# A change to a kernel

A Trainium2 kernel in raw Bass for eight cores. Each change is traced through the code before it is run; then its result is given, and at the end why.

## The inputs

From the reference program:

~~~python
kernel_name = 'mk_adaln_d1_jaxref_r4_36fe0e'
_drawn_inputs = setup_inputs
def setup_inputs(seed: int=0):
    np.random.seed(seed)
    _w = jnp.asarray
    def _L0_attn_setup():
        import jax, jax.numpy as jnp
        import numpy as np
        B, S, H_DIM = (2, 512, 512)
        N_HEADS, D_HEAD = (16, 128)
        key = jax.random.key(seed)
        k1, k2, k3 = jax.random.split(key, 3)
        x = jax.random.normal(k1, (B, S, H_DIM), dtype=jnp.float32)
        w_qkv = jax.random.normal(k2, (H_DIM, 3 * N_HEADS * D_HEAD), dtype=jnp.float32) * 0.02
        w_o = jax.random.normal(k3, (N_HEADS * D_HEAD, H_DIM), dtype=jnp.float32) * 0.02
        return {'x': x, 'w_qkv': w_qkv, 'w_o': w_o}
    _L0_attn_in = _L0_attn_setup()
    def _L0_ffn_setup():
        import jax, jax.numpy as jnp
        import numpy as np
        DIM = 512
        HID = 1408
        ZERO_POINT = 128.0
        def _qlinear(x, wq, scale):
            W = (wq.astype(jnp.float32) - ZERO_POINT) * scale[:, None]
            return jnp.einsum('bsd,hd->bsh', x, W)
        key = jax.random.key(seed)
        ks = jax.random.split(key, 7)
        B, S = (4, 512)
        sg = jax.random.uniform(ks[1], (HID,)) * (0.02 / np.sqrt(DIM)) + 0.0001
        su = jax.random.uniform(ks[3], (HID,)) * (0.02 / np.sqrt(DIM)) + 0.0001
        sd = jax.random.uniform(ks[5], (DIM,)) * (0.02 / np.sqrt(HID)) + 0.0001
        return {'x': jax.random.normal(ks[0], (B, S, DIM), dtype=jnp.float32), 'wq_gate': jax.random.randint(ks[2], (HID, DIM), 0, 64, dtype=jnp.int32), 's_gate': sg, 'wq_up': jax.random.randint(ks[4], (HID, DIM), 0, 64, dtype=jnp.int32), 's_up': su, 'wq_down': jax.random.randint(ks[6], (DIM, HID), 0, 64, dtype=jnp.int32), 's_down': sd}
    _L0_ffn_in = _L0_ffn_setup()
    _L0_c = _w((lambda *s: np.random.randn(*s).astype(np.float32) * 0.05)(8, 512))
    _L0_wmod = _w((lambda *s: np.random.randn(*s).astype(np.float32) * 0.05)(512, 6 * 512) * 512 ** (-0.5))
    _d = {'L0_attn_x': _L0_attn_in['x'], 'L0_attn_w_qkv': _L0_attn_in['w_qkv'], 'L0_attn_w_o': _L0_attn_in['w_o'], 'L0_ffn_wq_gate': _L0_ffn_in['wq_gate'], 'L0_ffn_s_gate': _L0_ffn_in['s_gate'], 'L0_ffn_wq_up': _L0_ffn_in['wq_up'], 'L0_ffn_s_up': _L0_ffn_in['s_up'], 'L0_ffn_wq_down': _L0_ffn_in['wq_down'], 'L0_ffn_s_down': _L0_ffn_in['s_down'], 'L0_c': _L0_c, 'L0_wmod': _L0_wmod}
    _x0 = _d['L0_attn_x']
    _d['L0_attn_x'] = jax.random.normal(jax.random.fold_in(jax.random.key(seed), 1), (8, 512, 512), dtype=_x0.dtype)
    del _x0
    return _d
def setup_inputs(seed=0):
    import zlib
    import numpy as np
    out = dict(_drawn_inputs(seed))
    spreads = {}
    factors = {'L0_ffn_s_gate': 8.0, 'L0_ffn_s_up': 8.0, 'L0_ffn_s_down': 8.0}
    for name, (base, spread) in spreads.items():
        noise = np.random.default_rng([zlib.crc32(name.encode()), seed]).standard_normal(out[name].shape)
        drawn = base * np.exp(spread * noise) if base else spread * noise
        out[name] = jnp.asarray(drawn.astype(out[name].dtype))
    for name, factor in factors.items():
        out[name] = (out[name] * factor).astype(out[name].dtype)
    return out
~~~

## The kernel

This version passes the check below. Parts that the changes do not touch are left out, as marked.

~~~python
import concourse.bass as bass
from concourse import mybir
from contextlib import ExitStack
B, S, D = 8, 512, 512
HEADS, DH = 16, 128
HID = 1408
P = 128
KT = D // P
ST = S // P
HT = HID // P
HALF = S // 2
GROUP = 4
SLOTS = 2 * GROUP
LAST = HEADS - 1
RAW = 4
ZERO_POINT = 128.0
EPS = 1e-5
NARROW = 2.0 ** 24
SCALE = float(DH) ** -0.5
RSQRT_SEED = float(0x5F1FFFF9)
RSQRT_A, RSQRT_B = 0.703952253, 2.38924456
HALLEY = 0.375 * RSQRT_A
WARM_UP = 32
HI, LO = 0, 1
SHIFT, SCALE1 = 0, 1
DVE_COLS = {2: 0, 3: 1}
POOL_COL = (1, SCALE1)
ROW_GA, ROW_SB, ROW_CB, ROW_GB = range(4)
GATE_A, GATE_B = 0, 1
BANK_K, BANK_QV, BANK_E, BANK_SUM = 4, 5, 6, 7
BANK_WIDE = 4
AHEAD = 4
PIECES = [(t, slice(0, D)) for t in range(ST - 1)] + [(ST - 1, slice(0, D // 2)), (ST - 1, slice(D // 2, D))]
POOL_ADDS, DVE_ADDS = (0, 1, 3), (2, 4)
WO_IN_UNIT = {2: [0, 1], 3: [2, 3], **{u: [u] for u in range(4, LAST - 1)}, LAST - 1: [LAST - 1, LAST]}
PART_UNIT = {ROW_GA: 0, ROW_SB: 4, ROW_CB: 6, ROW_GB: 8}
PART_OF = {u: r for r, u in PART_UNIT.items()}
PROJECTED = LAST - 1 - GROUP
FIRST_CHECK = 4
CHECKED = [HT - 1 - c for c in range(HT)]
def adaln_block(nc, x, wqkv, wo, wffn, scale_gate, scale_up, scale_down, c, wmod_cols, wmod_rows, out):
    f32, f32r, i32 = mybir.dt.float32, mybir.dt.float32r, mybir.dt.int32
    ALU, ACT, AX = mybir.AluOpType, mybir.ActivationFunctionType, mybir.AxisListType
    ctx = ExitStack()
    with ctx:
        def sb(name, shape, dt):
            return ctx.enter_context(nc.sbuf_tensor(name, shape, dt))
        def sem(name):
            return ctx.enter_context(nc.semaphore(name))
        def as_f32(ap):
            return ap.bitcast(f32)
        res = sb("res", [P, ST, D], f32)
# ... lines 53 to 58 left out
        wo_hl = sb("wo_hl", [P, SLOTS, 2, D], f32r)
        wqkv_raw = sb("wqkv_raw", [P, 2, 3, KT, DH], f32)
        w_hl = sb("w_hl", [P, 2, 2, 3 * D], f32r)
        wo_raw = sb("wo_raw", [P, 2, D], f32)
        prob_sum = sb("prob_sum", [P, S], f32)
        sum_hl = sb("sum_hl", [P, 2, S], f32r)
        v_raw = sb("v_raw", [P, S], f32)
# ... lines 66 to 69 left out
        gates = sb("gates", [P, 2, D], f32)
# ... lines 71 to 98 left out
        hid_hl = v_hl
        down = hF
        part, gate_sign = silu[:, 0, :], silu[:, 1, :]
        cols_part = {k: gate_sign[:, n * 2 * P:(n + 1) * 2 * P] for n, k in enumerate(DVE_COLS)}
        raw = w_int[:, :].rearrange("p (r n) -> p r n", r=RAW)
        staged = as_f32(w_int[:, :])
        cols_in = staged[:, 0:2 * KT * D].rearrange("p (k j a m) -> p k j a m", k=KT, j=KT, a=2)
        row_in = [staged[:, 2 * KT * D:3 * KT * D].rearrange("p (j n) -> p j n", j=KT), hF, hF, hF]
        ps = [ctx.enter_context(nc.psum_tensor(f"bank{i}", [P, 512], f32)) for i in range(8)]
# ... lines 108 to 111 left out
        d_wqk = [sem(f"d_wqk{i}") for i in range(2)]
        d_wv = [sem(f"d_wv{i}") for i in range(2)]
        d_w0 = [sem(f"d_w0_{a}") for a in "qkv"]
        d_wo = [sem(f"d_wo{i}") for i in range(2)]
        d_int = [sem(f"d_int{i}") for i in range(RAW)]
        d_out = [sem(f"d_out{t}") for t in range(ST)]
        s_const, s_ones, s_cs = sem("s_const"), sem("s_ones"), sem("s_cs")
        s_colpart, s_colpool, s_cols, s_mod1 = sem("s_colpart"), sem("s_colpool"), sem("s_cols"), sem("s_mod1")
        s_part, s_parthi, s_partlo, s_row, s_guard, s_rowdone = (sem("s_part"), sem("s_parthi"), sem("s_partlo"),
# ... lines 121 to 124 left out
        s_wqkhi, s_wqklo, s_wvhi, s_wvlo = sem("s_wqkhi"), sem("s_wqklo"), sem("s_wvhi"), sem("s_wvlo")
        s_wogate, s_wohi, s_wolo = sem("s_wogate"), sem("s_wohi"), sem("s_wolo")
# ... lines 127 to 134 left out
        s_guhi, s_gulo, s_dhi, s_dlo = sem("s_guhi"), sem("s_gulo"), sem("s_dhi"), sem("s_dlo")
        s_gate, s_up, s_silu, s_hid, s_hidhi, s_hidlo = (sem("s_gate"), sem("s_up"), sem("s_silu"), sem("s_hid"),
                                                         sem("s_hidhi"), sem("s_hidlo"))
        s_down, s_total, s_gated = sem("s_down"), sem("s_total"), sem("s_gated")
        s_fin_dve, s_fin_pool = sem("s_fin_dve"), sem("s_fin_pool")
        x_v = x.rearrange("(t p) d -> t p d", p=P)
        out_v = out.rearrange("(t p) d -> t p d", p=P)
        block = ctx.enter_context(nc.Block())
        DVE_LO = [(1, 2, 3), (0, 3), (0, 2, 3)]
        POOL_LO = [[k for k in range(KT) if k not in ks] for ks in DVE_LO]
        def item(which, k):
            return KT * which + k
        def int_loads(tile):
            checked = sum(1 for t in CHECKED if t % RAW == tile % RAW)
            return checked + (0 if tile < RAW else tile // RAW)
        def e_done(group):
            return ST * (group + 1)
        def ffn_weights(t, part_, p):
            if t % AHEAD < 2:
                return w_hl[:, t % AHEAD, p, part_ * D:(part_ + 1) * D]
            if t % AHEAD == 2:
                return (q_hl, k_hl, sum_hl)[part_][:, p, :]
            return wo_hl[:, part_, p, :]
        def bank_v(h):
            return BANK_QV if h else BANK_E
        def gate_bank(t):
            return 2 * (t - 2) if t in (2, 3) else 4 + t % 2
        def up_bank(t):
            return 2 * (t - 2) + 1 if t in (2, 3) else 6 + t % 2
        def banks_before(t):
            return t - 4 if t < 6 else t - 2
        def transposed(half, k):
            if half == 0:
                return ps[k // 2][:, k % 2 * HALF:(k % 2 + 1) * HALF]
            return ps[4 + k][:, HALF:S]
        @block.sync
        def _(sp):
            def load_w0(a):
                sp.dma_start(wqkv_raw[:, 0, a, :, :], wqkv[0, :, a, :, :]).then_inc(d_w0[a], 16)
            def load_wqk(h):
                if h >= 2:
                    sp.wait_ge(s_wqklo, 2 * (h - 1))
                sp.dma_start(wqkv_raw[:, h % 2, 0:2, :, :], wqkv[h, :, 0:2, :, :]).then_inc(d_wqk[h % 2], 16)
            def load_wv(h):
                if h >= 2:
                    sp.wait_ge(s_wvlo, h - 1)
                sp.dma_start(wqkv_raw[:, h % 2, 2, :, :], wqkv[h, :, 2, :, :]).then_inc(d_wv[h % 2], 16)
            def load_wo(h):
                sp.dma_start(wo_raw[:, h % 2, :], wo[h * DH:(h + 1) * DH, :]).then_inc(d_wo[h % 2], 16)
            def load_int(tile):
                sp.dma_start(raw[:, tile % RAW, :], wffn[tile, :, :]).then_inc(d_int[tile % RAW], 16)
            def load_row(r):
                sp.dma_start(row_in[r][:, :, :], wmod_rows[r, :, :, :]).then_inc(d_row[r], 16)
            sp.dma_start(cT[:, :], c).then_inc(d_c, 16)
            for t in range(ST):
                sp.dma_start(res[:, t, :], x_v[t, :, :]).then_inc(d_x[t], 16)
            for k in range(KT):
                sp.dma_start(cols_in[:, k, :, :, :], wmod_cols[k, :, :, :, :]).then_inc(d_cols[k], 16)
                if k == 2:
                    load_w0(0)
# ... lines 195 to 198 left out
            load_wv(1)
            sp.dma_start(sg_col[:, :], scale_gate).then_inc(d_scale, 16)
            sp.dma_start(su_col[:, :], scale_up).then_inc(d_scale, 16)
            sp.dma_start(sd_row[:, :], scale_down.partition_broadcast(P)).then_inc(d_scale, 16)
            load_wo(0)
            load_wo(1)
            load_wqk(2)
            load_wv(2)
            load_wqk(3)
            sp.wait_ge(s_hlo_dve, len(DVE_LO[0]))
            sp.wait_ge(s_hlo_pool, len(POOL_LO[0]))
            load_row(ROW_SB)
            for u in range(HEADS):
# ... lines 212 to 215 left out
                if u in PART_OF and ROW_SB <= PART_OF[u] < ROW_GB:
                    sp.wait_ge(s_part, KT * (PART_OF[u] + 1))
                    load_row(PART_OF[u] + 1)
                if u == FIRST_CHECK - 1:
                    sp.wait_ge(s_cols, KT)
                    sp.wait_ge(s_part, KT)
                    for n in range(RAW):
                        load_int(CHECKED[n])
                n = u - FIRST_CHECK + RAW
                if RAW <= n < HT:
                    sp.wait_ge(s_square, n - RAW + 1)
                    load_int(CHECKED[n])
                for h in WO_IN_UNIT.get(u, []):
                    if h + 2 < HEADS:
                        sp.wait_ge(s_wolo, h + 1)
                        load_wo(h + 2)
            for t in range(RAW, HT):
                sp.wait_ge(s_guhi, 2 * (t - RAW + 1))
                sp.wait_ge(s_dhi, t - RAW + 1)
                sp.wait_ge(s_gulo, 2 * (t - RAW + 1))
                sp.wait_ge(s_dlo, t - RAW + 1)
                load_int(t)
            for t in range(ST):
                for n, (tile, cols) in enumerate(PIECES):
                    if tile == t and n in POOL_ADDS:
                        sp.wait_ge(s_fin_pool, POOL_ADDS.index(n) + 1)
                    elif tile == t:
                        sp.wait_ge(s_fin_dve, DVE_ADDS.index(n) + 1)
                sp.dma_start(out_v[t, :, :], res[:, t, :]).then_inc(d_out[t], 16)
            for t in range(ST):
                sp.wait_ge(d_out[t], 16)
        @block.gpsimd
        def _(pool):
            pool.memset(ones[:, :], 1.0).then_inc(s_const, 1)
            pool.memset(neg_zero[:, :], -ZERO_POINT).then_inc(s_const, 1)
            pool.memset(shift_scale0[:, SHIFT:SHIFT + 1], 0.0).then_inc(s_const, 1)
            pool.memset(shift_scale0[:, SCALE1:SCALE1 + 1], 1.0).then_inc(s_const, 1)
            pool.memset(ident[:, :], 0.0).then_inc(s_const, 1)
            pool.wait_ge(s_const, 5)
            pool.affine_select(out=ident[:, :], in_=ident[:, :], compare_op=ALU.not_equal, fill=1.0, base=0,
                               pattern=[[-1, P]], channel_multiplier=1).then_inc(s_const, 1)
            def split_part(h, a):
                cols = slice(a * D, (a + 1) * D)
                return pool.tensor_tensor(w_hl[:, h % 2, LO, cols],
                                          wqkv_raw[:, h % 2, a, :, :].rearrange("p k n -> p (k n)"),
                                          as_f32(w_hl[:, h % 2, HI, cols]), ALU.subtract)
            def split_wqk(h, parts=(0, 1)):
                for a in parts:
                    pool.wait_ge(s_wqkhi, 2 * h + a + 1)
                    split_part(h, a).then_inc(s_wqklo, 1)
            def split_wv(h):
                pool.wait_ge(s_wvhi, h + 1)
                split_part(h, 2).then_inc(s_wvlo, 1)
            def gate_wo(h):
                pool.wait_ge(s_rowdone, 1)
                pool.wait_ge(d_wo[h % 2], 16 * (h // 2 + 1))
                pool.tensor_tensor(wo_raw[:, h % 2, :], wo_raw[:, h % 2, :], gates[:, GATE_A, :], ALU.mult).then_inc(s_wogate, 1)
            def split_wo(h):
                pool.wait_ge(s_wohi, h + 1)
                pool.tensor_tensor(wo_hl[:, h % SLOTS, LO, :], wo_raw[:, h % 2, :], as_f32(wo_hl[:, h % SLOTS, HI, :]),
                                   ALU.subtract).then_inc(s_wolo, 1)
            def split_h(which, cols):
                for k in POOL_LO[which]:
                    pool.wait_ge(s_hhi, item(which, k) + 1)
                    pool.tensor_tensor(hT_hl[:, LO, k, cols], hF[:, k, cols], as_f32(hT_hl[:, HI, k, cols]),
                                       ALU.subtract).then_inc(s_hlo_pool, 1)
            k, a = POOL_COL
            pool.wait_ge(d_cols[k], 16)
            pool.wait_ge(s_cs, 1)
            pool.tensor_tensor(part.rearrange("p (j m) -> p j m", j=KT), cols_in[:, k, :, a, :],
                               cS[:, :].unsqueeze(2).broadcast_to([P, KT, P]), ALU.mult).then_inc(s_colpool, 1)
            for n, half in enumerate((2 * P, P)):
                pool.wait_ge(s_colpool, n + 1)
                pool.tensor_tensor(part[:, 0:half], part[:, 0:half], part[:, half:2 * half], ALU.add).then_inc(s_colpool, 1)
            split_wqk(0, [0])
            split_h(0, slice(0, S))
# ... lines 292 to 294 left out
            for u in range(LAST):
# ... lines 296 to 300 left out
                if u + 1 < HEADS:
                    split_wv(u + 1)
                pool.wait_ge(s_sumhi, u + 1)
                pool.tensor_tensor(sum_hl[:, LO, :], prob_sum[:, :], as_f32(sum_hl[:, HI, :]), ALU.subtract).then_inc(s_sumlo, 1)
                for h in heads:
# ... lines 306 to 316 left out
        def _(act):
# ... lines 318 to 321 left out
            act.wait_ge(s_const, 6)
            act.activation(ones_r[:, :], ident[:, :], ACT.Copy, scale=0.0, bias=1.0).then_inc(s_ones, 1)
            def w0_hi(a):
                act.wait_ge(d_w0[a], 16)
                act.activation(w_hl[:, 0, HI, a * D:(a + 1) * D], wqkv_raw[:, 0, a, :, :].rearrange("p k n -> p (k n)"),
                               ACT.Copy).then_inc(s_wvhi if a == 2 else s_wqkhi, 1)
            def wqk_hi(h):
                act.wait_ge(d_wqk[h % 2], 16 * ((h + 1) // 2))
                if h >= 2:
                    act.wait_ge(s_k, h - 1)
                act.activation(w_hl[:, h % 2, HI, 0:2 * D],
                               wqkv_raw[:, h % 2, 0:2, :, :].rearrange("p a k n -> p (a k n)"), ACT.Copy).then_inc(s_wqkhi, 2)
            def wv_hi(h):
                act.wait_ge(d_wv[h % 2], 16 * ((h + 1) // 2))
                if h >= 2:
                    act.wait_ge(s_v, h - 1)
                act.activation(w_hl[:, h % 2, HI, 2 * D:3 * D],
                               wqkv_raw[:, h % 2, 2, :, :].rearrange("p k n -> p (k n)"), ACT.Copy).then_inc(s_wvhi, 1)
            def wo_hi(h):
                act.wait_ge(s_wogate, h + 1)
                if h >= SLOTS:
                    act.wait_ge(s_e, e_done(h // GROUP - 2))
                act.activation(wo_hl[:, h % SLOTS, HI, :], wo_raw[:, h % 2, :], ACT.Copy).then_inc(s_wohi, 1)
            def q_hi(h):
                act.wait_ge(s_q, h + 1)
                act.activation(q_hl[:, HI, :], ps[BANK_QV][:, :], ACT.Copy, scale=SCALE).then_inc(s_qhi, 1)
            def k_hi(h):
                act.wait_ge(s_k, h + 1)
                act.activation(k_hl[:, HI, :], ps[BANK_K][:, :], ACT.Copy).then_inc(s_khi, 1)
            def exps(u):
                if u:
                    act.wait_ge(s_psum, u)
                for j in range(ST):
                    act.wait_ge(s_max, ST * u + j + 1)
                    act.activation(prob[:, j, :], ps[j][:, :], ACT.Exp, bias=neg_max[:, j:j + 1],
                                   accum_out=row_sum[:, j:j + 1]).then_inc(s_prob, 1)
            def sum_hi(u):
                act.wait_ge(s_psum, u + 1)
                if u:
                    act.wait_ge(s_sum, u)
                act.activation(sum_hl[:, HI, :], prob_sum[:, :], ACT.Copy).then_inc(s_sumhi, 1)
            def v_copy(u):
                act.wait_ge(s_v, u + 1)
                if u:
                    act.wait_ge(s_vsum, u)
                act.activation(v_raw[:, :], ps[bank_v(u)][:, :], ACT.Copy).then_inc(s_vraw, 1)
            def v_hi(u):
                act.wait_ge(s_vsum, u + 1)
                if u >= SLOTS:
                    act.wait_ge(s_e, e_done(u // GROUP - 2))
                act.activation(v_hl[:, u % SLOTS, HI, :], v_sum[:, :], ACT.Copy).then_inc(s_vhi, 1)
            def part_hi(n):
                act.wait_ge(s_part, KT * ((ROW_GA, ROW_GB)[n] + 1))
                act.activation(part_hl[:, HI, :], part, ACT.Copy).then_inc(s_parthi, 1)
            def square(n):
                tile = CHECKED[n]
                loads = sum(1 for t in CHECKED[:n + 1] if t % RAW == tile % RAW)
                act.wait_ge(d_int[tile % RAW], 16 * loads)
                keep = tile < RAW
                if keep:
                    act.wait_ge(s_part, 4 * KT)
                act.activation(squared if keep else as_f32(raw[:, tile % RAW, :]), raw[:, tile % RAW, :], ACT.Square,
                               bias=neg_zero[:, :], accum_out=squares[:, n:n + 1]).then_inc(s_square, 1)
            def modulate(k, cols, in_, shift, scale):
                act.activation(hF[:, k, cols], in_, ACT.Identity, scale=scale, bias=shift).then_inc(s_hF, 1)
            def modulate_half(half):
                cols = slice(half * HALF, (half + 1) * HALF)
                for k in range(KT):
                    act.wait_ge(s_xT, KT + 2 * half + k // 2 + 1)
                    modulate(k, cols, transposed(half, k), mod2[:, SHIFT, k:k + 1], mod2[:, SCALE1, k:k + 1])
            def gate_up_weights(t):
                act.wait_ge(d_int[t % RAW], 16 * int_loads(t))
                if t >= AHEAD:
                    act.wait_ge(s_up, t - AHEAD + 1)
                elif t < 2:
                    act.wait_ge(s_v, HEADS - 1 + t)
                elif t == 2:
                    act.wait_ge(s_score, ST * HEADS)
                else:
                    act.wait_ge(s_before, 1)
                if t % AHEAD < 2:
                    act.activation(w_hl[:, t % AHEAD, HI, 0:2 * D], raw[:, t % RAW, 0:2 * D], ACT.Copy,
                                   bias=-ZERO_POINT).then_inc(s_guhi, 2)
                else:
                    for a in range(2):
                        act.activation(ffn_weights(t, a, HI), raw[:, t % RAW, a * D:(a + 1) * D], ACT.Copy,
                                       bias=-ZERO_POINT).then_inc(s_guhi, 1)
            def down_weights(t):
                if t >= AHEAD:
                    act.wait_ge(s_down, t - AHEAD + 1)
                elif t == 2:
                    act.wait_ge(s_sum, HEADS)
                act.activation(ffn_weights(t, 2, HI), raw[:, t % RAW, 2 * D:3 * D], ACT.Copy,
                               bias=-ZERO_POINT).then_inc(s_dhi, 1)
            act.wait_ge(s_shift, 1)
            act.activation(xn[:, ST - 1, :], res[:, ST - 1, :], ACT.Identity, scale=rstd[:, ST - 1:ST],
# ... lines 418 to 474 left out
                    down_weights(t)
                if 0 < t <= HT - AHEAD:
                    gate_up_weights(t + AHEAD - 1)
        @block.vector
        def _(dve):
            chain = [0]
            def steps_done():
                dve.wait_ge(s_chain, chain[0])
            def count(ins):
                ins.then_inc(s_chain, 1)
                chain[0] += 1
            def link(ins):
                count(ins)
                steps_done()
            def ln_stats(t):
                count(dve.bn_stats(bn[:, t, :], res[:, t, :]))
            def ln_rstd(tiles):
                a, b = tiles[0], tiles[-1] + 1
                v, r, y = var[:, a:b], rstd[:, a:b], step[:, a:b]
# ... lines 494 to 506 left out
            def normalise(t):
                dve.tensor_scalar(xn[:, t, :], res[:, t, :], mv[:, t, 0:1], rstd[:, t:t + 1],
                                  ALU.subtract, ALU.mult).then_inc(s_xn, 1)
            def h_hi(which, cols, k):
                dve.wait_ge(s_hF, item(which, k) + 1)
                dve.tensor_copy(hT_hl[:, HI, k, cols], hF[:, k, cols]).then_inc(s_hhi, 1)
            def h_lo(which, cols, k):
                dve.wait_ge(s_hhi, item(which, k) + 1)
                dve.tensor_tensor(hT_hl[:, LO, k, cols], hF[:, k, cols], as_f32(hT_hl[:, HI, k, cols]),
                                  ALU.subtract).then_inc(s_hlo_dve, 1)
            def split_h(which, cols):
                for pair in ((0, 1), (2, 3)):
                    for k in pair:
                        h_hi(which, cols, k)
                    for k in pair:
                        if k in DVE_LO[which]:
                            h_lo(which, cols, k)
            def maxima(u):
                for j in range(ST):
                    dve.wait_ge(s_score, ST * u + j + 1)
                    dve.tensor_reduce(neg_max[:, j:j + 1], ps[j][:, :], AX.X, ALU.max, negate=True).then_inc(s_max, 1)
# ... lines 528 to 543 left out
            def q_lo(h):
                dve.wait_ge(s_qhi, h + 1)
                dve.scalar_tensor_tensor(q_hl[:, LO, :], ps[BANK_QV][:, :], SCALE, as_f32(q_hl[:, HI, :]),
                                         ALU.mult, ALU.subtract).then_inc(s_qlo, 1)
            def k_lo(h):
                dve.wait_ge(s_khi, h + 1)
                dve.tensor_tensor(k_hl[:, LO, :], ps[BANK_K][:, :], as_f32(k_hl[:, HI, :]), ALU.subtract).then_inc(s_klo, 1)
            def scale_v(u):
                dve.wait_ge(s_vraw, u + 1)
                dve.wait_ge(s_sum, u + 1)
                dve.tensor_tensor(v_sum[:, :], v_raw[:, :], ps[BANK_SUM][:, :], ALU.mult).then_inc(s_vsum, 1)
            def v_lo(u):
                dve.wait_ge(s_vhi, u + 1)
                dve.tensor_tensor(v_hl[:, u % SLOTS, LO, :], v_sum[:, :], as_f32(v_hl[:, u % SLOTS, HI, :]),
                                  ALU.subtract).then_inc(s_vlo, 1)
            def accumulate(n, t, bank):
                dve.wait_ge(s_e, n + 1)
                dve.tensor_tensor(res[:, t, :], ps[bank][:, :], res[:, t, :], ALU.add).then_inc(s_acc, 1)
            def row_part(r, first=0, end=KT):
                if first == 0:
                    dve.wait_ge(d_row[r], 16)
                    if r:
                        dve.wait_ge(s_row, r)
                    dve.tensor_scalar(part, row_in[r][:, 0, :], cS[:, 0:1], None, ALU.mult).then_inc(s_part, 1)
                for j in range(max(first, 1), end):
                    dve.wait_ge(s_part, KT * r + j)
                    dve.scalar_tensor_tensor(part, row_in[r][:, j, :], cS[:, j:j + 1], part, ALU.mult, ALU.add).then_inc(s_part, 1)
            def part_lo(n):
                dve.wait_ge(s_parthi, n + 1)
                dve.tensor_tensor(part_hl[:, LO, :], part, as_f32(part_hl[:, HI, :]), ALU.subtract).then_inc(s_partlo, 1)
# ... lines 574 to 595 left out
            def col_part(k, between=()):
                n, a = list(DVE_COLS).index(k), DVE_COLS[k]
                dve.wait_ge(d_cols[k], 16)
                dve.wait_ge(s_cs, 1)
                total = cols_part[k][:, a * P:2 * P]
                cols = lambda j: cols_in[:, k, j, a:2, :].rearrange("p a m -> p (a m)")
                dve.tensor_scalar(total, cols(0), cS[:, 0:1], None, ALU.mult).then_inc(s_colpart, 1)
                for j in range(1, KT):
                    if j <= len(between):
                        between[j - 1]()
                    dve.wait_ge(s_colpart, KT * n + j)
                    dve.scalar_tensor_tensor(total, cols(j), cS[:, j:j + 1], total, ALU.mult, ALU.add).then_inc(s_colpart, 1)
            def mod1_cols(k):
                dve.wait_ge(s_cols, k + 1)
                dve.tensor_tensor(mod1[:, k, :], ps[4 + k % 3][:, 0:2], shift_scale0[:, :], ALU.add).then_inc(s_mod1, 1)
# ... lines 611 to 667 left out
            def accumulate_last(t):
                accumulate(PROJECTED + t, t, t)
                dve.wait_ge(s_acc, PROJECTED + t + 1)
                ln_stats(t)
# ... lines 672 to 685 left out
            def gate_up_lo(t):
                dve.wait_ge(s_guhi, 2 * (t + 1))
                for a in range(2):
                    lo_part(t, a).then_inc(s_gulo, 1)
            def down_lo(t):
                dve.wait_ge(s_dhi, t + 1)
                lo_part(t, 2).then_inc(s_dlo, 1)
            def lo_part(t, a):
                return dve.scalar_tensor_tensor(ffn_weights(t, a, LO), raw[:, t % RAW, a * D:(a + 1) * D], -ZERO_POINT,
                                                as_f32(ffn_weights(t, a, HI)), ALU.add, ALU.subtract)
            def ffn(narrow):
                if narrow:
                    dve.sem_inc(s_gulo, 2 * HT)
                    dve.sem_inc(s_dlo, HT)
                else:
                    for t in range(AHEAD):
                        gate_up_lo(t)
                        down_lo(t)
                for t in range(HT):
                    dve.wait_ge(s_silu, t + 1)
                    dve.wait_ge(s_up, t + 1)
                    dve.scalar_tensor_tensor(hidF[:, t % 2, :], ps[up_bank(t)][:, :], su_col[:, t:t + 1], silu[:, t % 2, :],
                                             ALU.mult, ALU.mult).then_inc(s_hid, 1)
                    dve.wait_ge(s_hid, t + 1)
                    if t >= 4:
                        dve.wait_ge(s_down, t - 3)
                    dve.tensor_copy(hid_hl[:, t % 4, HI, :], hidF[:, t % 2, :]).then_inc(s_hidhi, 1)
                    dve.wait_ge(s_hidhi, t + 1)
                    dve.tensor_tensor(hid_hl[:, t % 4, LO, :], hidF[:, t % 2, :], as_f32(hid_hl[:, t % 4, HI, :]),
                                      ALU.subtract).then_inc(s_hidlo, 1)
                    if not narrow:
                        if t >= AHEAD:
                            down_lo(t)
                        if 0 < t <= HT - AHEAD:
                            gate_up_lo(t + AHEAD - 1)
# ... lines 721 to 723 left out
            with dve.Else():
                ffn(False)
            def gated(n, t, cols):
                dve.wait_ge(s_total, t + 1)
                dve.tensor_tensor(down[:, t, cols], ps[t][:, cols], gates[:, GATE_B, cols], ALU.mult).then_inc(s_gated, 1)
            def add(n, t, cols):
                dve.wait_ge(s_gated, n + 1)
                dve.tensor_tensor(res[:, t, cols], res[:, t, cols], down[:, t, cols], ALU.add).then_inc(s_fin_dve, 1)
            for n in range(3):
                gated(n, *PIECES[n])
# ... lines 734 to 738 left out
        def _(pe):
            ALL_PASSES = ((LO, HI), (HI, LO), (HI, HI))
            def product(out_, lhsT_hl, rhs_hl, start, stop, passes=ALL_PASSES):
                for n, (left, right) in enumerate(passes):
                    ins = pe.matmul(out_, lhsT_hl(left), rhs_hl(right), start=start and n == 0,
                                    stop=stop and n == len(passes) - 1)
                return ins
            def wait_h(which, k):
                for ks, s_hlo in ((DVE_LO, s_hlo_dve), (POOL_LO, s_hlo_pool)):
                    if k in ks[which]:
                        pe.wait_ge(s_hlo, sum(len(before) for before in ks[:which]) + ks[which].index(k) + 1)
            def products_of_h(out_, weights, which, cols, steps, start, stop):
                for n, (k, (left, right)) in enumerate(steps):
                    if right == HI:
                        pe.wait_ge(s_hhi, item(which, k) + 1)
                    else:
                        wait_h(which, k)
                    ins = pe.matmul(out_, weights(left, k), hT_hl[:, right, k, cols], start=start and n == 0,
                                    stop=stop and n == len(steps) - 1)
                return ins
            def project_first_q(his, los, start, stop):
                steps = [(k, (w, HI)) for k in his for w in (LO, HI)] + [(k, (HI, LO)) for k in los]
                return products_of_h(ps[BANK_QV][:, :], lambda p, k: w_hl[:, 0, p, k * DH:(k + 1) * DH], 0, slice(0, S),
                                     steps, start, stop)
            def project(a, h, bank, blocks=range(KT)):
                for k in blocks:
                    o = a * D + k * DH
                    last = product(ps[bank][:, :], lambda p: w_hl[:, h % 2, p, o:o + DH],
                                   lambda p: hT_hl[:, p, k, :], k == 0, k == KT - 1)
                if blocks[-1] == KT - 1:
                    last.then_inc((s_q, s_k, s_v)[a], 1)
            def project_q(h, blocks=range(KT)):
                pe.wait_ge(s_wqklo, 2 * h + 1)
                if h <= 2:
                    pe.wait_ge(s_qlo, h)
                else:
                    pe.wait_ge(s_vraw, h - 1)
                project(0, h, BANK_QV, blocks)
            def project_k(h, blocks=range(KT)):
                pe.wait_ge(s_wqklo, 2 * h + 2)
                project(1, h, BANK_K, blocks)
            def project_v(h, blocks=range(KT)):
                pe.wait_ge(s_wvlo, h + 1)
                if 0 < h < LAST:
                    pe.wait_ge(s_qlo, h + 2)
                elif h == LAST:
                    pe.wait_ge(s_vraw, h)
                project(2, h, bank_v(h), blocks)
            def scores(u):
                pe.wait_ge(s_qlo, u + 1)
                pe.wait_ge(s_klo, u + 1)
                for j in range(ST):
                    product(ps[j][:, :], lambda p: q_hl[:, p, j * P:(j + 1) * P], lambda p: k_hl[:, p, :],
                            True, True).then_inc(s_score, 1)
            def query_sums(u):
                pe.wait_ge(s_sumlo, u + 1)
                if u - 1 in PART_OF:
                    pe.wait_ge(s_rowdone, PART_OF[u - 1] + 1)
                elif u:
                    pe.wait_ge(s_vsum, u)
                for p in (LO, HI):
                    ins = pe.matmul(ps[BANK_SUM][:, :], ones_r[:, :], sum_hl[:, p, :], start=p == LO, stop=p == HI)
                ins.then_inc(s_sum, 1)
            def project_out(bank, t, heads, start, stop):
                for h in heads:
                    ins = product(ps[bank][:, :], lambda p: v_hl[:, h % SLOTS, p, t * P:(t + 1) * P],
                                  lambda p: wo_hl[:, h % SLOTS, p, :], start and h == heads[0], stop and h == heads[-1])
                return ins
            def project_group(u):
                group, t = u // GROUP - 1, u % ST
                heads = range(GROUP * group, GROUP * (group + 1))
                pe.wait_ge(s_vlo, heads[-1] + 1)
                pe.wait_ge(s_wolo, heads[-1] + 1)
                if u > GROUP:
                    pe.wait_ge(s_acc, u - GROUP)
                project_out(BANK_E, t, heads, True, True).then_inc(s_e, 1)
            def modulation_row(u, r):
                pe.wait_ge(s_vsum, u)
                if r in (ROW_GA, ROW_GB):
                    pe.wait_ge(s_partlo, (ROW_GA, ROW_GB).index(r) + 1)
                    for p in (LO, HI):
                        ins = pe.matmul(ps[BANK_SUM][:, :], ones_r[:, :], part_hl[:, p, :], start=p == LO, stop=p == HI)
                else:
                    pe.wait_ge(s_part, KT * (r + 1))
                    for k in range(KT):
                        ins = pe.matmul(ps[BANK_SUM][:, k:k + 1], part[:, k * P:(k + 1) * P], ones[:, :], start=True, stop=True)
                ins.then_inc(s_row, 1)
            def warm(count):
                for i in range(count):
                    pe.transpose(ps[7][:, i % 4 * P:(i % 4 + 1) * P], ident[:, :], ident[:, :])
# ... lines 829 to 845 left out
            def transpose_tile(t):
                half, o = t // 2, t % 2 * P
                pe.wait_ge(s_xn, ST + t)
                for k in range(KT):
                    ins = pe.transpose(transposed(half, k)[:, o:o + P], xn[:, t, k * P:(k + 1) * P], ident[:, :])
                    if t % 2 and k % 2:
                        ins.then_inc(s_xT, 1)
            def gate_up(t, cols, passes, which=None, done=True, between=None):
                for half, (bank, sem_done, sem_read) in enumerate(((gate_bank(t), s_gate, s_silu), (up_bank(t), s_up, s_hid))):
                    if t >= AHEAD:
# ... lines 856 to 865 left out
                        ins.then_inc(sem_done, 1)
                    if between and half == 0:
                        between()
            def project_down(t, tiles, passes):
                for j in tiles:
                    ins = product(ps[j][:, :], lambda p: hid_hl[:, t % 4, p, j * P:(j + 1) * P],
                                  lambda p: ffn_weights(t, 2, p), t == 0, t == HT - 1, passes)
                return ins
            def ffn(narrow):
                gu_passes = ((HI, LO), (HI, HI)) if narrow else ALL_PASSES
                down_passes = ((LO, HI), (HI, HI)) if narrow else ALL_PASSES
                gu_ready, d_ready = (s_guhi, s_dhi) if narrow else (s_gulo, s_dlo)
                def wait_down(t):
                    pe.wait_ge(s_hidlo, t + 1)
                    pe.wait_ge(d_ready, t + 1)
                def transpose_second():
                    for t in (2, 3):
                        transpose_tile(t)
                if not narrow:
                    transpose_second()
                    for k in range(KT):
                        wait_h(2, k)
                for half in range(2):
                    for t in range(AHEAD):
                        pe.wait_ge(gu_ready, 2 * (t + 1))
                        gate_up(t, slice(half * HALF, (half + 1) * HALF), gu_passes, 1 + half if t == 0 else None, half == 1,
                                transpose_second if narrow and (half, t) == (0, 2) else None)
                for t in range(AHEAD, HT):
                    pe.wait_ge(gu_ready, 2 * (t + 1))
                    gate_up(t, slice(0, S), gu_passes)
                    if t == AHEAD:
                        pe.wait_ge(s_hid, AHEAD)
                    wait_down(t - AHEAD)
                    project_down(t - AHEAD, range(ST), down_passes).then_inc(s_down, 1)
                wait_down(HT - AHEAD)
                project_down(HT - AHEAD, range(ST), down_passes)
                a, b, last = range(HT - AHEAD + 1, HT)
                wait_down(a)
                wait_down(b)
                project_down(a, (0,), down_passes)
                project_down(b, (0,), down_passes)
                project_down(a, (1,), down_passes)
                wait_down(last)
                for j in range(ST):
                    if j > 1:
                        project_down(a, (j,), down_passes)
                    if j:
                        project_down(b, (j,), down_passes)
                    project_down(last, (j,), down_passes).then_inc(s_total, 1)
            pe.wait_ge(s_const, 6)
            with pe.Fori(0, WARM_UP // 4):
                warm(4)
# ... lines 918 to 930 left out
            modulation_col(2, SCALE1)
            pe.wait_ge(s_wqklo, 1)
            pe.wait_ge(s_mod1, 2)
            modulation_col(3, SHIFT)
# ... lines 935 to 1001 left out
def kernel(**inputs):
# ... lines 1003 to 1012 left out
        "wffn": _np.concatenate([hid_tiles(a["L0_ffn_wq_gate"]), hid_tiles(a["L0_ffn_wq_up"]),
                                 a["L0_ffn_wq_down"].T.reshape(HT, P, D)], axis=2),
# ... lines 1015 to 1025 left out
    t = {name: nc.dram_tensor(name, v.shape, _mybir.dt.from_np(v.dtype), kind="ExternalInput").ap() for name, v in maps[0].items()}
    out = nc.dram_tensor("out", (S, D), _mybir.dt.float32, kind="ExternalOutput").ap()
    adaln_block(nc, t["x"], t["wqkv"], t["wo"], t["wffn"], t["scale_gate"], t["scale_up"], t["scale_down"],
                t["c"], t["wmod_cols"], t["wmod_rows"], out)
    res = _run(nc, maps, core_ids=list(range(B))).results
    return _np.stack([r["out"] for r in res])
~~~

## The check

Each version is built for the chip and then run in the instruction-level simulator with its race detector on. The run must end, and the outputs must be finite and agree with the reference within bounds. A version can fail by a data race, a semaphore race, a deadlock, NaN or inf, wrong values, a read of memory that it has not written, or a refusal by the build. The simulator fills memory that was never written with NaN and refuses most reads of bytes that still belong to an earlier tile. The race detector takes semaphore waits and drains, with what follows from them, as order. Queue order serves between TensorE's matmuls and transposes, except in the row-tile case below; on another engine it does not order a compute instruction's write after an earlier compute instruction's read, whatever the distance. It also counts as data races, when nothing orders them, two engines on one PSUM bank and 32-partition quadrant, reads included; two matmuls from different row tiles of one tiling mode into one bank and quadrant; and two Pool instructions in which different Q7 cores both read or both write the same 16 partitions, the cores being counted from each operand's start partition. A wait on an engine's compute instruction covers its earlier compute instructions. Most reads of SBUF or PSUM bytes last written under another tensor's name are refused, padding included.

## Change 1, to the kernel above

~~~diff
--- before.py
+++ after.py
@@ -13,6 +13,8 @@
 SLOTS = 2 * GROUP
 LAST = HEADS - 1
 RAW = 4
+SPARE = 2
+WO_RAW = 3
 ZERO_POINT = 128.0
 EPS = 1e-5
 NARROW = 2.0 ** 24
@@ -32,11 +34,13 @@
 AHEAD = 4
 PIECES = [(t, slice(0, D)) for t in range(ST - 1)] + [(ST - 1, slice(0, D // 2)), (ST - 1, slice(D // 2, D))]
 POOL_ADDS, DVE_ADDS = (0, 1, 3), (2, 4)
+SP_STORES, ACT_STORES = (0, 2, 4), (1, 3)
 WO_IN_UNIT = {2: [0, 1], 3: [2, 3], **{u: [u] for u in range(4, LAST - 1)}, LAST - 1: [LAST - 1, LAST]}
 PART_UNIT = {ROW_GA: 0, ROW_SB: 4, ROW_CB: 6, ROW_GB: 8}
 PART_OF = {u: r for r, u in PART_UNIT.items()}
 PROJECTED = LAST - 1 - GROUP
 FIRST_CHECK = 4
+FIRST_LOAD = 2
 CHECKED = [HT - 1 - c for c in range(HT)]
 def adaln_block(nc, x, wqkv, wo, wffn, scale_gate, scale_up, scale_down, c, wmod_cols, wmod_rows, out):
     f32, f32r, i32 = mybir.dt.float32, mybir.dt.float32r, mybir.dt.int32
@@ -59,7 +63,7 @@
         wo_hl = sb("wo_hl", [P, SLOTS, 2, D], f32r)
         wqkv_raw = sb("wqkv_raw", [P, 2, 3, KT, DH], f32)
         w_hl = sb("w_hl", [P, 2, 2, 3 * D], f32r)
-        wo_raw = sb("wo_raw", [P, 2, D], f32)
+        wo_raw = sb("wo_raw", [P, WO_RAW, D], f32)
         prob_sum = sb("prob_sum", [P, S], f32)
         sum_hl = sb("sum_hl", [P, 2, S], f32r)
         v_raw = sb("v_raw", [P, S], f32)
@@ -101,6 +105,7 @@
         part, gate_sign = silu[:, 0, :], silu[:, 1, :]
         cols_part = {k: gate_sign[:, n * 2 * P:(n + 1) * 2 * P] for n, k in enumerate(DVE_COLS)}
         raw = w_int[:, :].rearrange("p (r n) -> p r n", r=RAW)
+        spare = wqkv_raw[:, :, :, :, :].rearrange("p b a k n -> p b (a k n)").bitcast(i32)
         staged = as_f32(w_int[:, :])
         cols_in = staged[:, 0:2 * KT * D].rearrange("p (k j a m) -> p k j a m", k=KT, j=KT, a=2)
         row_in = [staged[:, 2 * KT * D:3 * KT * D].rearrange("p (j n) -> p j n", j=KT), hF, hF, hF]
@@ -112,9 +117,10 @@
         d_wqk = [sem(f"d_wqk{i}") for i in range(2)]
         d_wv = [sem(f"d_wv{i}") for i in range(2)]
         d_w0 = [sem(f"d_w0_{a}") for a in "qkv"]
-        d_wo = [sem(f"d_wo{i}") for i in range(2)]
+        d_wo = [sem(f"d_wo{i}") for i in range(WO_RAW)]
         d_int = [sem(f"d_int{i}") for i in range(RAW)]
-        d_out = [sem(f"d_out{t}") for t in range(ST)]
+        d_spare = [sem(f"d_spare{i}") for i in range(SPARE)]
+        d_out = [sem(f"d_out{n}") for n in range(len(PIECES))]
         s_const, s_ones, s_cs = sem("s_const"), sem("s_ones"), sem("s_cs")
         s_colpart, s_colpool, s_cols, s_mod1 = sem("s_colpart"), sem("s_colpool"), sem("s_cols"), sem("s_mod1")
         s_part, s_parthi, s_partlo, s_row, s_guard, s_rowdone = (sem("s_part"), sem("s_parthi"), sem("s_partlo"),
@@ -145,8 +151,26 @@
         def item(which, k):
             return KT * which + k
         def int_loads(tile):
-            checked = sum(1 for t in CHECKED if t % RAW == tile % RAW)
-            return checked + (0 if tile < RAW else tile // RAW)
+            return sum(1 for t in CHECKED if t % RAW == tile % RAW)
+        def ffn_raw(t):
+            slot = t if t < RAW + SPARE else t - RAW - SPARE
+            return raw[:, slot, :] if slot < RAW else spare[:, slot - RAW, :]
+        def wait_ffn_raw(engine, t):
+            if t < RAW:
+                engine.wait_ge(d_int[t], 16 * int_loads(t))
+            elif t < RAW + SPARE:
+                engine.wait_ge(d_spare[t - RAW], 16)
+            elif t < 2 * RAW + SPARE:
+                engine.wait_ge(d_int[t - RAW - SPARE], 16 * (int_loads(t - RAW - SPARE) + 1))
+            else:
+                engine.wait_ge(d_spare[t - 2 * RAW - SPARE], 32)
+        def store(engine, n):
+            t, cols = PIECES[n]
+            if n in POOL_ADDS:
+                engine.wait_ge(s_fin_pool, POOL_ADDS.index(n) + 1)
+            else:
+                engine.wait_ge(s_fin_dve, DVE_ADDS.index(n) + 1)
+            engine.dma_start(out_v[t, :, cols], res[:, t, cols]).then_inc(d_out[n], 16)
         def e_done(group):
             return ST * (group + 1)
         def ffn_weights(t, part_, p):
@@ -180,7 +204,7 @@
                     sp.wait_ge(s_wvlo, h - 1)
                 sp.dma_start(wqkv_raw[:, h % 2, 2, :, :], wqkv[h, :, 2, :, :]).then_inc(d_wv[h % 2], 16)
             def load_wo(h):
-                sp.dma_start(wo_raw[:, h % 2, :], wo[h * DH:(h + 1) * DH, :]).then_inc(d_wo[h % 2], 16)
+                sp.dma_start(wo_raw[:, h % WO_RAW, :], wo[h * DH:(h + 1) * DH, :]).then_inc(d_wo[h % WO_RAW], 16)
             def load_int(tile):
                 sp.dma_start(raw[:, tile % RAW, :], wffn[tile, :, :]).then_inc(d_int[tile % RAW], 16)
             def load_row(r):
@@ -200,8 +224,8 @@
             sp.dma_start(sg_col[:, :], scale_gate).then_inc(d_scale, 16)
             sp.dma_start(su_col[:, :], scale_up).then_inc(d_scale, 16)
             sp.dma_start(sd_row[:, :], scale_down.partition_broadcast(P)).then_inc(d_scale, 16)
-            load_wo(0)
-            load_wo(1)
+            for h in range(WO_RAW):
+                load_wo(h)
             load_wqk(2)
             load_wv(2)
             load_wqk(3)
@@ -216,34 +240,36 @@
                 if u in PART_OF and ROW_SB <= PART_OF[u] < ROW_GB:
                     sp.wait_ge(s_part, KT * (PART_OF[u] + 1))
                     load_row(PART_OF[u] + 1)
-                if u == FIRST_CHECK - 1:
+                for h in WO_IN_UNIT.get(u, []):
+                    if h + WO_RAW < HEADS:
+                        sp.wait_ge(s_wolo, h + 1)
+                        load_wo(h + WO_RAW)
+                n = u - FIRST_LOAD
+                if n == 0:
                     sp.wait_ge(s_cols, KT)
                     sp.wait_ge(s_part, KT)
-                    for n in range(RAW):
-                        load_int(CHECKED[n])
-                n = u - FIRST_CHECK + RAW
                 if RAW <= n < HT:
                     sp.wait_ge(s_square, n - RAW + 1)
+                if 0 <= n < HT:
                     load_int(CHECKED[n])
-                for h in WO_IN_UNIT.get(u, []):
-                    if h + 2 < HEADS:
-                        sp.wait_ge(s_wolo, h + 1)
-                        load_wo(h + 2)
-            for t in range(RAW, HT):
-                sp.wait_ge(s_guhi, 2 * (t - RAW + 1))
-                sp.wait_ge(s_dhi, t - RAW + 1)
-                sp.wait_ge(s_gulo, 2 * (t - RAW + 1))
-                sp.wait_ge(s_dlo, t - RAW + 1)
-                load_int(t)
-            for t in range(ST):
-                for n, (tile, cols) in enumerate(PIECES):
-                    if tile == t and n in POOL_ADDS:
-                        sp.wait_ge(s_fin_pool, POOL_ADDS.index(n) + 1)
-                    elif tile == t:
-                        sp.wait_ge(s_fin_dve, DVE_ADDS.index(n) + 1)
-                sp.dma_start(out_v[t, :, :], res[:, t, :]).then_inc(d_out[t], 16)
-            for t in range(ST):
-                sp.wait_ge(d_out[t], 16)
+            sp.wait_ge(s_wqklo, 2 * HEADS)
+            sp.wait_ge(s_wvlo, HEADS)
+            for t in range(RAW, RAW + SPARE):
+                sp.dma_start(ffn_raw(t), wffn[t, :, :]).then_inc(d_spare[t - RAW], 16)
+            for t in range(RAW + SPARE, HT):
+                before = t - RAW - SPARE
+                sp.wait_ge(s_guhi, 2 * (before + 1))
+                sp.wait_ge(s_dhi, before + 1)
+                sp.wait_ge(s_gulo, 2 * (before + 1))
+                sp.wait_ge(s_dlo, before + 1)
+                if before < RAW:
+                    sp.dma_start(ffn_raw(t), wffn[t, :, :]).then_inc(d_int[before], 16)
+                else:
+                    sp.dma_start(ffn_raw(t), wffn[t, :, :]).then_inc(d_spare[before - RAW], 16)
+            for n in SP_STORES:
+                store(sp, n)
+            for n in range(len(PIECES)):
+                sp.wait_ge(d_out[n], 16)
         @block.gpsimd
         def _(pool):
             pool.memset(ones[:, :], 1.0).then_inc(s_const, 1)
@@ -268,11 +294,11 @@
                 split_part(h, 2).then_inc(s_wvlo, 1)
             def gate_wo(h):
                 pool.wait_ge(s_rowdone, 1)
-                pool.wait_ge(d_wo[h % 2], 16 * (h // 2 + 1))
-                pool.tensor_tensor(wo_raw[:, h % 2, :], wo_raw[:, h % 2, :], gates[:, GATE_A, :], ALU.mult).then_inc(s_wogate, 1)
+                pool.wait_ge(d_wo[h % WO_RAW], 16 * (h // WO_RAW + 1))
+                pool.tensor_tensor(wo_raw[:, h % WO_RAW, :], wo_raw[:, h % WO_RAW, :], gates[:, GATE_A, :], ALU.mult).then_inc(s_wogate, 1)
             def split_wo(h):
                 pool.wait_ge(s_wohi, h + 1)
-                pool.tensor_tensor(wo_hl[:, h % SLOTS, LO, :], wo_raw[:, h % 2, :], as_f32(wo_hl[:, h % SLOTS, HI, :]),
+                pool.tensor_tensor(wo_hl[:, h % SLOTS, LO, :], wo_raw[:, h % WO_RAW, :], as_f32(wo_hl[:, h % SLOTS, HI, :]),
                                    ALU.subtract).then_inc(s_wolo, 1)
             def split_h(which, cols):
                 for k in POOL_LO[which]:
@@ -341,7 +367,7 @@
                 act.wait_ge(s_wogate, h + 1)
                 if h >= SLOTS:
                     act.wait_ge(s_e, e_done(h // GROUP - 2))
-                act.activation(wo_hl[:, h % SLOTS, HI, :], wo_raw[:, h % 2, :], ACT.Copy).then_inc(s_wohi, 1)
+                act.activation(wo_hl[:, h % SLOTS, HI, :], wo_raw[:, h % WO_RAW, :], ACT.Copy).then_inc(s_wohi, 1)
             def q_hi(h):
                 act.wait_ge(s_q, h + 1)
                 act.activation(q_hl[:, HI, :], ps[BANK_QV][:, :], ACT.Copy, scale=SCALE).then_inc(s_qhi, 1)
@@ -390,7 +416,7 @@
                     act.wait_ge(s_xT, KT + 2 * half + k // 2 + 1)
                     modulate(k, cols, transposed(half, k), mod2[:, SHIFT, k:k + 1], mod2[:, SCALE1, k:k + 1])
             def gate_up_weights(t):
-                act.wait_ge(d_int[t % RAW], 16 * int_loads(t))
+                wait_ffn_raw(act, t)
                 if t >= AHEAD:
                     act.wait_ge(s_up, t - AHEAD + 1)
                 elif t < 2:
@@ -400,18 +426,18 @@
                 else:
                     act.wait_ge(s_before, 1)
                 if t % AHEAD < 2:
-                    act.activation(w_hl[:, t % AHEAD, HI, 0:2 * D], raw[:, t % RAW, 0:2 * D], ACT.Copy,
+                    act.activation(w_hl[:, t % AHEAD, HI, 0:2 * D], ffn_raw(t)[:, 0:2 * D], ACT.Copy,
                                    bias=-ZERO_POINT).then_inc(s_guhi, 2)
                 else:
                     for a in range(2):
-                        act.activation(ffn_weights(t, a, HI), raw[:, t % RAW, a * D:(a + 1) * D], ACT.Copy,
+                        act.activation(ffn_weights(t, a, HI), ffn_raw(t)[:, a * D:(a + 1) * D], ACT.Copy,
                                        bias=-ZERO_POINT).then_inc(s_guhi, 1)
             def down_weights(t):
                 if t >= AHEAD:
                     act.wait_ge(s_down, t - AHEAD + 1)
                 elif t == 2:
                     act.wait_ge(s_sum, HEADS)
-                act.activation(ffn_weights(t, 2, HI), raw[:, t % RAW, 2 * D:3 * D], ACT.Copy,
+                act.activation(ffn_weights(t, 2, HI), ffn_raw(t)[:, 2 * D:3 * D], ACT.Copy,
                                bias=-ZERO_POINT).then_inc(s_dhi, 1)
             act.wait_ge(s_shift, 1)
             act.activation(xn[:, ST - 1, :], res[:, ST - 1, :], ACT.Identity, scale=rstd[:, ST - 1:ST],
@@ -475,6 +501,8 @@
                     down_weights(t)
                 if 0 < t <= HT - AHEAD:
                     gate_up_weights(t + AHEAD - 1)
+            for n in ACT_STORES:
+                store(act, n)
         @block.vector
         def _(dve):
             chain = [0]
@@ -691,7 +719,7 @@
                 dve.wait_ge(s_dhi, t + 1)
                 lo_part(t, 2).then_inc(s_dlo, 1)
             def lo_part(t, a):
-                return dve.scalar_tensor_tensor(ffn_weights(t, a, LO), raw[:, t % RAW, a * D:(a + 1) * D], -ZERO_POINT,
+                return dve.scalar_tensor_tensor(ffn_weights(t, a, LO), ffn_raw(t)[:, a * D:(a + 1) * D], -ZERO_POINT,
                                                 as_f32(ffn_weights(t, a, HI)), ALU.add, ALU.subtract)
             def ffn(narrow):
                 if narrow:
@@ -724,7 +752,7 @@
             with dve.Else():
                 ffn(False)
             def gated(n, t, cols):
-                dve.wait_ge(s_total, t + 1)
+                dve.wait_ge(s_total, n + 1)
                 dve.tensor_tensor(down[:, t, cols], ps[t][:, cols], gates[:, GATE_B, cols], ALU.mult).then_inc(s_gated, 1)
             def add(n, t, cols):
                 dve.wait_ge(s_gated, n + 1)
@@ -866,10 +894,10 @@
                         ins.then_inc(sem_done, 1)
                     if between and half == 0:
                         between()
-            def project_down(t, tiles, passes):
+            def project_down(t, tiles, passes, cols=slice(0, D)):
                 for j in tiles:
-                    ins = product(ps[j][:, :], lambda p: hid_hl[:, t % 4, p, j * P:(j + 1) * P],
-                                  lambda p: ffn_weights(t, 2, p), t == 0, t == HT - 1, passes)
+                    ins = product(ps[j][:, cols], lambda p: hid_hl[:, t % 4, p, j * P:(j + 1) * P],
+                                  lambda p: ffn_weights(t, 2, p)[:, cols], t == 0, t == HT - 1 and cols.stop == D, passes)
                 return ins
             def ffn(narrow):
                 gu_passes = ((HI, LO), (HI, HI)) if narrow else ALL_PASSES
@@ -911,7 +939,9 @@
                         project_down(a, (j,), down_passes)
                     if j:
                         project_down(b, (j,), down_passes)
-                    project_down(last, (j,), down_passes).then_inc(s_total, 1)
+                    for tile, cols in PIECES:
+                        if tile == j:
+                            project_down(last, (j,), down_passes, cols).then_inc(s_total, 1)
             pe.wait_ge(s_const, 6)
             with pe.Fori(0, WARM_UP // 4):
                 warm(4)
~~~

### Trace

1. The diff, hunk by hunk.
 - Constants: `SPARE = 2`, `WO_RAW = 3`, `SP_STORES`, `ACT_STORES`, `FIRST_LOAD = 2`.
 - `wo_raw` goes from 2 to 3 slots of `D` f32, and `d_wo` goes from 2 to 3 semaphores.
 - `spare` is an i32 view of `wqkv_raw`. `d_spare` has two semaphores, and `d_out` has five instead of four.
 - `int_loads`, `ffn_raw`, `wait_ffn_raw` and `store` are new or rewritten helpers.
 - SP: three first `load_wo`; int loads from unit 2, one per unit; FFN tiles 4 to 10 loaded through raw and spare slots; stores 0, 2, 4.
 - Pool and ACT: `wo_raw` indices modulo 3. ACT and DVE read `ffn_raw(t)`. ACT issues stores 1 and 3.
 - DVE `gated` waits `s_total` at `n + 1` instead of `t + 1`.
 - PE `project_down` takes `cols`, and the last tile is issued per entry of `PIECES` with one `s_total` increment each.

2. `wo_raw` rotation. Before overwriting slot `h % 3`, SP runs `sp.wait_ge(s_wolo, h + 1)` and then `load_wo(h + WO_RAW)`. Head 3 reuses slot 0 after `s_wolo >= 1`. That increment is `split_wo(0)`, which read slot 0 last, after `s_wohi`, hence after ACT's read.
 `gate_wo` waits `16 * (h // WO_RAW + 1)`: head 0 gives 16, head 3 gives 32 on `d_wo[0]`, head 15 gives 96 on `d_wo[0]`. Heads 0, 3, 6, 9, 12 and 15 make six loads, 96. No two loads of one semaphore are in flight, because the second follows Pool's wait on the first. The rotation closes.
 The tensor grows by 512 x 4 = 2048 bytes per partition. Declarations are left out, so the total cannot be formed.

3. Int loads starting at unit 2. `cols_in` and `row_in[0]` occupy `staged`, the same bytes as `raw`: 4096 + 2048 = 6144 words, four slots of 1536. Could a load land on unread modulation weights? At `n == 0` SP still waits `s_cols >= KT` and `s_part >= KT`, the same two waits the removed lines made, before `load_int(CHECKED[0])`. Loads for n = 1, 2, 3 follow on the same sequencer, after those waits.
 At u = 6, n = 4: `s_square >= 1`, and tile 10 and tile 6 share slot 2, so square 0 has read it. At u = 12, n = 10: `s_square >= 7`, tile 0 replaces tile 4 (n = 6). Loading stays within the old bound: old n = 4 came at unit 4, new at unit 6. The ACT calls that square tiles are left out; the new waits are reached later than the old ones and ask for the same counts.

4. Which tiles remain in raw when the FFN begins? `CHECKED` runs 10 down to 0. Slot 0 receives 8, 4, 0; slot 1 receives 9, 5, 1; slot 2 receives 10, 6, 2; slot 3 receives 7, 3. So `int_loads` is 3, 3, 3, 2, and tiles 0 to 3 sit there last. `wait_ffn_raw` for t = 0 waits 48 and for t = 3 waits 32, which match.

5. Spare slots. Tile 4 uses `spare[:, 0, :]`, tile 5 `spare[:, 1, :]`, tiles 6 to 9 raw slots 0 to 3, tile 10 spare 0. Each spare row is 3 * 4 * 128 = 1536 elements, equal to a raw slot. Is `wqkv_raw` still being read when DMA writes it? SP first waits `s_wqklo >= 32` and `s_wvlo >= 16`, which cover Pool's low splits of every head; those splits waited on ACT's high copies. The name is still `wqkv_raw`, so no other tensor's bytes are involved.
 For t = 6, `before = 0`: waits `s_guhi >= 2`, `s_dhi >= 1`, `s_gulo >= 2`, `s_dlo >= 1`, then `d_int[0]` rises to 64, and the reader waits 16 * (3 + 1) = 64. For t = 9, `d_int[3]` reaches 48, as the reader expects. For t = 10, `before = 4`, `d_spare[0]` reaches 32 and the reader's `else` branch waits `d_spare[0] >= 32`. In the narrow branch `dve.sem_inc(s_gulo, 2 * HT)` and `dve.sem_inc(s_dlo, HT)` satisfy the low waits, and DVE reads no raw tile there.

6. Could this loading order deadlock? `gate_up_weights(10)` is issued at t = 7 of ACT's loop and needs tile 10, whose load needs `s_dhi >= 5`, made by `down_weights(4)` at t = 4. SP meets the waits in tile order 6, 7, 8, 9, 10, each served by earlier ACT and DVE work. No cycle appears.

7. Stores. `store(act, 1)` waits `s_fin_pool >= 2`, `store(act, 3)` waits 3, `store(sp, 2)` waits `s_fin_dve >= 1`, and `store(sp, 4)` waits 2. The halves of tile 3 are disjoint columns, so storing piece 3 does not touch the bytes of piece 4. SP waits for all five `d_out`. ACT is an HWDGE issuer by the Trainium skill's DMA page, so a plain f32 store there is legal.

8. The last projection. `PIECES` is (0, 0:512), (1, 0:512), (2, 0:512), (3, 0:256), (3, 256:512). At j = 3 the PE runs `project_down(a, (3,))`, `project_down(b, (3,))`, then for each piece `project_down(last, (j,), down_passes, cols).then_inc(s_total, 1)`. The count `s_total` goes 1, 2, 3 for banks 0 to 2, then 4 after `ps[3][:, 0:256]` and 5 after `ps[3][:, 256:512]`. There is no wait between the fourth and fifth group. `start` is false for t = 10, so no bits are cleared and the sums themselves are right.

9. Who reads bank 3, and when? `gated(n, t, cols)` does `dve.wait_ge(s_total, n + 1)`, then reads `ps[t][:, cols]`. For n = 3, t = 3 it waits `s_total >= 4` and reads `ps[3][:, 0:256]`. That count is met when the first half ends. The PE is then free to write `ps[3][:, 256:512]`, two or three matmuls over all 128 partitions, and only the fifth increment marks their end.
 Do disjoint columns make this safe? 512 f32 columns are 2048 bytes, exactly one bank, and both accesses cover all four quadrants. The Trainium skill's PSUM page says that a TensorE write and a VectorE read in one bank and quadrant collide even at disjoint columns, and that guarding must be by bank. The check counts the pair as a data race.

10. Is there any order by another route? PE does not wait on `s_gated` between the pieces, and `s_total >= 4` says nothing about the later matmuls. Before the change, `t + 1 = 4` on tile 3 was incremented only after the whole bank. The calls for n = 3 and 4 lie partly in left-out lines 734 to 738. `add` and the stores use five pieces, and `add` waits `s_gated >= n + 1`, so piece 3 is gated fourth, before piece 4, whose own wait for 5 comes too late to help.

11. Forecast. Slot rotations, load counts and stores close. The pair in step 9 is unordered on every schedule, in both the narrow and the wide branch: DVE reading the first half of bank 3 against PE writing its second half. Nothing found earlier in the run fails, so a PSUM bank conflict, reported as a data race, is expected first.

Verdict before the run: it fails with a data race (chance of passing: 4 in 100).

### Result

The version failed with a data race.

~~~text
PsumBankConflict: PSUM bank conflict (core 0): DVE READ(bank3) and the earlier PE WRITE(bank3) both use PSUM bank 3, partitions 0-31, and nothing orders them: the earlier instruction is PE instruction #1427 and engine DVE is only synchronized with PE instructions through #1425.
Prior Instruction I-3767 :  PE Matmult out=[dt.float32@bank3_set+256:[[512, 128], [1, 256]]] in=[dt.float32r@sum_hl_set+256:[[1024, 128], [1, 256]], dt.float32r@v_hl_set+2432:[[8192, 128], [1, 128]]] start_tensor_calc=False stop_tensor_calc=True tile_size=(128, 128) tile_position=(0, 0)  update:S[s_total]++1
Current Instruction I-2047 : DVE TensorTensor wait:S[s_total]>=4 out=[dt.float32@hF_set+1536:[[2048, 128], [1, 256]]] in=[dt.float32@bank3_set:[[512, 128], [1, 256]], dt.float32@gates_set+512:[[1024, 128], [1, 256]]] op=AluOpType.mult  update:S[s_gated]++1
~~~

## Trying a fix

Step 9 found it: DVE's wait s_total>=4 covers PE only through #1425, while PE #1427 writes bank3 columns from 256. A repair must hold each read until its bank's last piece; counting pieces up to tile t does this, leaving tiles 0 to 2 unchanged.

~~~diff
--- before.py
+++ after.py
@@ -753,5 +753,5 @@
                 ffn(False)
             def gated(n, t, cols):
-                dve.wait_ge(s_total, n + 1)
+                dve.wait_ge(s_total, sum(1 for tile, _ in PIECES if tile <= t))
                 dve.tensor_tensor(down[:, t, cols], ps[t][:, cols], gates[:, GATE_B, cols], ALU.mult).then_inc(s_gated, 1)
             def add(n, t, cols):
~~~

The counts become 1, 2, 3, 5 and 5, and PE raises s_total exactly five times without waiting on s_gated, so no deadlock arises and bank 3 is read only after its last matmul. The half-bank stores, one of them on the ACT queue, are exercised after this point, and a left-out caller could hide another fault. The printed waits for them close, so a pass is likely. Chance of passing: 91 in 100.

The patched version passed the check.

The pass confirms the wait placement in the narrow branch; the wide branch was not run, nor was the patched version run on a chip. The patch cures the fault, holding the first-half read until bank 3 is finished. The try says that a repair must do this, but giving the second half another bank would also keep the two apart. It gives up that read's overlap with the PE's second half, so the column split of the last projection no longer lets DVE start early. The count of 5 for piece 4 rests on a partly left-out call.

## Why change 1 failed

The deciding rule, from the Trainium skill's PSUM page, is order by bank and quadrant: 512 f32 columns are one 2 KiB bank, so disjoint halves do not separate two engines. Before the change, one whole-bank projection carried the count that both readers of tile 3 awaited. A chip is exposed too: the page reports `PSUM_COLLISION` and wrong data where such accesses overlap; whether these two do was not run.

The trace in hindsight. The forecast was right, by the real cause. Step 8 found the fifth increment after the fourth with no wait between; step 9 tied it to a read of bank 3; step 10 excluded another order.

Steps 4, 5, 8 and 9 hold. Recounted: loads per raw slot 3, 3, 3, 2; six loads of slot 0 of `wo_raw`, 96; tile 6 waits 64, tile 9 waits 48, tile 10 waits 32.

In step 3, "reached later" holds for the waits on `s_square`: those on `s_cols` and `s_part` move from unit 3 to unit 2, with the same counts. Step 3 rested partly on left-out ACT lines and step 10 on the partly left-out calls of `gated`; the message confirms the call for piece 3 by showing the wait of 4 with 256 columns.

The patched version keeps the `wo_raw` rotation, the spare slots, the split stores and the split projection, and its pass shows no fault in these parts in the branch that the simulator ran. The message's instruction numbers leave two matmuls in the second half, so that branch is the narrow one. DVE's reads of `ffn_raw(t)` in the wide branch were not run.

To carry over. When a matmul output is split by columns so that another engine can start on the first part, check whether both parts lie in one PSUM bank and 32-partition quadrant. If they do, a wait for the matmul that wrote the reader's columns is not enough: either the reader waits for the last matmul there, or the later matmuls wait for the reader, or the second part goes to another bank or quadrant.
